# A change to a kernel

A Trainium2 kernel in raw Bass. Each change is traced through the code before it is run; then its result is given, and at the end why.

## The inputs

The reference program's inputs, by name, type and shape:

~~~text
x: float32 [12500, 256]
src: int32 [200000]
dst: int32 [200000]
L0_gnn_W_neigh: float32 [256, 256]
L0_gnn_W_self: float32 [256, 256]
L0_gnn_b_self: float32 [256]
L1_gnn_W0: float32 [256, 256]
L1_gnn_al0: float32 [4, 64]
L1_gnn_ar0: float32 [4, 64]
L1_gnn_b0: float32 [256]
L1_gnn_W1: float32 [256, 256]
L1_gnn_al1: float32 [4, 64]
L1_gnn_ar1: float32 [4, 64]
L1_gnn_b1: float32 [256]
~~~

## The kernel

This version passes the check below. Parts that the changes do not touch are left out, as marked.

~~~python
from contextlib import ExitStack
from dataclasses import dataclass
import concourse.bass as bass
from concourse import mybir
F32 = mybir.dt.float32
I32 = mybir.dt.int32
ACT = mybir.ActivationFunctionType
ALU = mybir.AluOpType
AX = mybir.AxisListType
P = 128
NODES, D, EDGES = 12500, 256, 200000
HEADS, HD = 4, 64
NT = -(-NODES // P)
NPAD = NT * P
NTAB = NPAD + 2 * P
LAST_ROWS = NODES - (NT - 1) * P
CT = 16
CE = CT * P
SLOTS = 3
NCH = -(-EDGES // CE)
# ... lines 21 to 25 left out
QUADS, QT = 4, 4
QE = QT * P
ROWS = HEADS * CT
TURN = 1024
AW = HEADS * (HD + 1)
ROW = AW + HEADS
ACC_TILES = NT + 2
GROUP, HALF = 14, 7
NG = NT // GROUP
# ... lines 35 to 39 left out
PAD_NODE = NPAD - 1
REC = 2 * CT + 2 * QUADS
# ... lines 42 to 56 left out
        return self.by(-1)
def gnn_kernel(nc, x, src, dst, w_neigh, w_self, b_self,
               w0, al0, ar0, b0, w1, al1, ar1, b1, out):
    ctx = ExitStack()
    with ctx:
        def sb(name, shape, dt=F32):
            return ctx.enter_context(nc.sbuf_tensor(name, shape, dt))
        def pb(name, shape):
# ... lines 65 to 80 stand in the diff
        h0_tab = dram("h0_tab", (NPAD, D))
        z_tab = dram("z_tab", (NTAB, ROW))
        x1_tab = dram("x1_tab", (NTAB, D))
        hin_tab = dram("hin_tab", (NTAB, D))
        rec_tab = dram("rec_tab", (NCH + 1, P, REC), I32)
        pen_rows = dram("pen_rows", (NCH, HEADS, CT, P + 2))
        chain_tab = dram("chain_tab", (NCH, 2 * CT))
        base_tab = dram("base_tab", (NCH, QUADS), I32)
        turn_tab = dram("turn_tab", (NCH, QUADS), I32)
# ... lines 90 to 97 left out
        base_row = sb("base_row", [1, (NCH + 1) * QUADS], I32)
        rounds_i = sb("rounds_i", [1, 2], I32)
        ident = sb("ident", [P, P])
        lanes = sb("lanes", [P, P])
        lane_col = sb("lane_col", [P, 1])
        tile_mask = sb("tile_mask", [ROWS, CT])
        head_mask = sb("head_mask", [ROWS, HEADS])
        head_rows = sb("head_rows", [HEADS, ROWS])
        first_rows = sb("first_rows", [ROWS, HEADS])
        one_c = sb("one_c", [P, 1])
        eps_c = sb("eps_c", [P, 1])
        w_self_neigh = sb("w_self_neigh", [P, 4, D])
        wsT, wnT = w_self_neigh[:, 0:2, :], w_self_neigh[:, 2:4, :]
# ... lines 111 to 117 left out
        wz = [sb(f"wz{i}", [P, 2, D + 2 * HEADS]) for i in range(2)]
        attn = [sb(f"attn{i}", [P, 2, 2 * HEADS]) for i in range(2)]
        bias = [sb(f"bias{i}", [P, D]) for i in range(3)]
# ... lines 121 to 126 left out
        pen = soft_buf(ROWS, SLOTS * (P + 2)).rearrange("p (s c) -> p s c", s=SLOTS)
# ... lines 128 to 142 left out
        stats = sb("stats", [P, GROUP, 6])
        mvg = sb("mvg", [P, GROUP, 2])
        rstd = sb("rstd", [P, GROUP])
        nbias = sb("nbias", [P, GROUP])
# ... lines 147 to 159 left out
        flat = slots[:, :, :, :].rearrange("p a b c -> p (a b c)")
        H = HALF * D
        in_a = flat[:, 0:2 * H].rearrange("p (s t d) -> p s t d", s=2, t=HALF)
        in_b = flat[:, 2 * H:4 * H].rearrange("p (s t d) -> p s t d", s=2, t=HALF)
        z_out = flat[:, 4 * H:4 * H + 2 * HALF * ROW].rearrange("p (s t d) -> p s t d", s=2, t=HALF)
        hot = onehot[:, :, :, :].rearrange("p a b c -> p (a b c)")
# ... lines 166 to 168 left out
        accf = acc[:, :]
        def loop(eng, start, end):
            return nc.Fori(start, end, engines=bass.OrderedEngineSet([eng.engine]), hint_back_edge=True)
        def acc_cols(tile, lo, n):
            return accf[:, bass.ds(tile * AW + lo, n)]
        pair = [pb(f"pair{i}", [P, 2, 512]) for i in range(2)]
        banks = [pair[i // 2][:, i % 2, :] for i in range(BANKS)]
        ps_x = pb("ps_x", [P, 512])
        ps_w = pb("ps_w", [P, 512])
# ... lines 178 to 184 left out
        pool_turn = sem("pool_turn")
        dve_turn = sem("dve_turn")
        pe_turn = sem("pe_turn")
        sp_turn = sem("sp_turn")
# ... lines 189 to 193 left out
        d_i = edge_buf(CE + 2, I32)
        s_i = edge_buf(CE, I32)
        d_f = edge_buf(CE + 2)
        s_f = edge_buf(CE)
        start_f = edge_buf(CE + 1)
        pen_f = edge_buf(CE + 1)
        ch_f = edge_buf(2 * CT)
        lane_ei = edge_buf(CE, I32)
        over_i = edge_buf(CE, I32)
        b_turn = edge_buf(QUADS, I32)
        turn_f = edge_buf(CE)
        lane_f = edge_buf(CE)
        b_first = edge_buf(QUADS, I32)
        b_last = edge_buf(QUADS, I32)
        span_i = edge_buf(QUADS, I32)
        span_f = edge_buf(QUADS)
# ... lines 210 to 228 stand in the diff
                pool.memset(ident[:, :], 0.0)
                pool.memset(er_nodes[:, :], 0.0)
                pool.memset(base_row[:, NCH * QUADS:], 0)
                pool.memset(one_c[:, :], 1.0)
                pool.memset(eps_c[:, :], LN_EPS)
                pool.memset(zero_c[:, :], 0.0)
                pool.iota(cap_i, [[1, NCH]], base=-1, channel_multiplier=0)
# ... lines 236 to 324 stand in the diff
                                                       w[:, a, b * P:b * P + P], ident[:, :])
                    last.then_inc(s_wt, 1)
                    if kind == "Z":
                        pe.wait_ge(s_wc, n + 1)
                        if to:
                            pe.wait_ge(s_mk, to)
                        for a in range(2):
                            for b in range(2):
# ... lines 333 to 342 stand in the diff
                    ins.then_inc(s_ev, 1)
                    dve.wait_ge(s_ev, step[0])
                V.tensor_copy(s_f, s_i)
                V.tensor_single_scalar(b_first, d_i[:, 1:1 + CE:QE], 7, op=ALU.logical_shift_right)
                V.tensor_single_scalar(b_turn, d_i[:, 1:1 + CE:QE], P - 1, op=ALU.bitwise_and)
                firsts = d_i[:, 1:1 + CE:QE]
                V.tensor_tensor(span_i, d_last, firsts, ALU.subtract)
# ... lines 350 to 355 left out
                V.tensor_scalar(pen_f, start_f, NEG, None, ALU.mult)
                V.tensor_tensor(ch_f[:, 0:CT], d_f[:, P:CE + 1:P], d_f[:, 0:CE:P], ALU.not_equal)
                then(V.tensor_tensor(ch_f[:, CT:2 * CT], d_f[:, 1:CE + 1:P], d_f[:, P + 1:CE + 2:P], ALU.not_equal))
                V.tensor_scalar(ch_f, ch_f, NEG, None, ALU.mult)
                V.tensor_single_scalar(b_last, span_i, 7, op=ALU.logical_shift_right)
                then(V.tensor_single_scalar(over_i, over_i, 7, op=ALU.logical_shift_right))
                V.tensor_copy(span_f, b_last)
# ... lines 363 to 420 stand in the diff
                    to, done = ((rec_stage_i[:, 0:NCH, 0:CT], s_sT), (rec_stage[:, 0:NCH, CT:2 * CT], s_dT))[j % 2]
                    V.tensor_copy(to[:, :, j // 2],
                                  pair[j % 2][:, 0, 0:NCH]).then_inc(done, 1)
# ... lines 424 to 431 stand in the diff
                for w, op in enumerate((ALU.is_le, ALU.is_gt)):
                    V.tensor_scalar(rec_stage[:, 0:NCH, 2 * CT + w:REC:2],
                                    turn_bf.rearrange("p (c q) -> p c q", q=QUADS),
                                    lane_col[:, 0:1], None, op).then_inc(s_side, 1)
                row = [0]
                def then(ins):
# ... lines 438 to 444 stand in the diff
                keep = rows[:, 6 * P:6 * P + 4]
                V.memset(twos, float(PAIRS))
                V.memset(upto[0][:, 0:1], 0.0)
                V.memset(upto[1][:, 0:1], 0.0)
                for m in range(PAIRS):
                    V.memset(slot_row[:, PAIRS * NCH + m:PAIRS * NCH + m + 1], NT + m)
                then(V.tensor_copy(cap, cap_i))
# ... lines 452 to 462 left out
                then(V.tensor_scalar(rounds_i[:, 1:2], left[:, 0:1], 1.0, None, ALU.add))
                for m in range(PAIRS):
                    for i in range(2):
                        to = (ready, last_row[:, m:PAIRS * NCH:PAIRS])[i]
                        then(V.tensor_tensor(room, upto[i][:, 1:], upto[i][:, 0:NCH], ALU.subtract))
                        then(V.tensor_scalar(room, room, float(m), None, ALU.is_gt))
                        then(V.tensor_scalar(to, upto[i][:, 0:NCH], float(-NT), None, ALU.add))
# ... lines 470 to 573 stand in the diff
            def sm(n, count=None):
                s[n] = (stage_sem(f"agg_{n}") if count is None else
                        [stage_sem(f"agg_{n}{i}") for i in range(count)])
            for n in ("onehot", "sums", "added", "wz0", "base"):
                sm(n)
            sm("rec", UNROLL)
            s["rows"] = [sem(f"{name}_rows{i}") for i in range(SLOTS)]
# ... lines 581 to 597 left out
            with nc.Block() as block:
                @block.vector
                def _(dve):
                    if not gat:
                        nc.vector.memset(slots[:, :, :, D:D + 1], 1.0)
                        nc.vector.memset(node_z[:, :, :], 1.0)
                    else:
                        nc.vector.memset(er_x[:, :], 0.0)
                @block.gpsimd
                def _(pool):
                    pool.memset(carry[:, :], NEG)
# ... lines 609 to 627 left out
            def x1_load(sp, tiles):
                for m in range(PAIRS):
                    sp.dma_start(node_in[:, m, :], tile_rows(x1_tab, tiles[m])).then_inc(s["node_xin"], 16)
# ... lines 631 to 748 left out
            with nc.Fori(0, rounds if gat else sage_rounds) as rnd:
# ... lines 750 to 772 left out
                        def load(g, c, peeled, last=False, ahead=True):
                            n = g.n + c
                            k = slot(c)
                            if not peeled:
                                sp.wait_ge(s["added"], 2 * (g.q + QUADS * (c - SLOTS + 1)))
                            if ahead:
                                record_load(n + SLOTS, (c + SLOTS) % UNROLL)
                            if gat:
                                if not peeled:
                                    sp.wait_ge(s["weights"], g.n + c - (SLOTS - 1))
                                sp.dma_start(pen[:, k, :], pen_rows[bass.ds(n, 1), :, :, :]
                                             .rearrange("c h t p -> (c h t) p")).then_inc(s["tables"][k], 16)
                                sp.dma_start(chain_pen[:, k, :], chain_tab[bass.ds(n, 1), :]
                                             .broadcast_to([HEADS, 2 * CT])).then_inc(s["tables"][k], 16)
                            else:
                                self_load(g, c, peeled, last)
# ... lines 789 to 1311 left out
                with nc.Block() as block:
                    @block.vector
                    def _(dve):
# ... lines 1315 to 1322 left out
                        V.tensor_copy(base_row[:, 0:NCH * QUADS], row_f).then_inc(b0_, 1)
                        if not gat:
                            row_n = in_a[0:1, 1, 0:2, :].rearrange("p t d -> p (t d)")
                            V.tensor_scalar(left[:, 0:1], left[:, 0:1], 1.0, None, ALU.subtract).then_inc(b0_, 1)
# ... lines 1327 to 1329 left out
                            for m in range(PAIRS):
                                V.tensor_scalar(row_n[:, m:PAIRS * NCH:PAIRS], last_row[:, m:PAIRS * NCH:PAIRS],
                                                left[:, 1:2], float(NT + m), ALU.mult, ALU.add).then_inc(b0_, 1)
# ... lines 1333 to 1335 left out
                    def _(pool):
                        pool.memset(carry[:, :], NEG)
                        pool.inc_swdge_sem(s["rows"], [16 * CT * u for u in USES], mode="sub")
                clear_stage_sems()
            ends_at = [DONE + m for m in range(PAIRS)]
            s_back = sem(f"{name}_back")
            with nc.Block() as block:
                @block.gpsimd
                def _(pool):
                    pool.iota(lane_i, [[1, P]], base=0, channel_multiplier=0).then_inc(s_back, 1)
                    pool.wait_ge(s_back, 1)
                    pool.tensor_copy(lanes[:, :], lane_i)
                @block.sync
                def _(sp):
                    sp.dma_start(base_row[:, 0:NCH * QUADS], base_tab.rearrange("c q -> (c q)").unsqueeze(0)).then_inc(s_back_d, 16)
                    if not gat:
                        x1_load(sp, ends_at)
                        x1_h_store(sp, 0, ends_at)
                        z_store(sp, 0, ends_at)
                        sp.wait_ge(s["node_xout"], 16 * PAIRS)
                        node_stored(sp, 1)
                    sp.wait_ge(s_back_d, 16 * back_count[0])
                if not gat:
                    @block.vector
                    def _(dve):
                        means(dve, 0, ends_at, True)
                        x1_norm(dve, 0)
                        z_tails(dve, 0, ends_at)
                    @block.tensor
                    def _(pe):
                        mean_transposes(pe, 0, True)
                        mean_products(pe, 0, True)
                        h_transposes(pe, 0)
                        z_products(pe, 0)
                    @block.scalar
                    def _(act):
                        mean_copy(act, 0, True)
                        norm_std(act, 0)
                        norm_relu(act, 0, True)
                        h_copy(act, 0)
                        z_copies(act, 0, True)
            if not gat:
                clear_stage_sems()
        s_back_d = sem("s_back_d")
# ... lines 1380 to 1385 stand in the diff
            s_load = [stage_sem(f"node_load{i}") for i in range(2)]
            s_x1l = [stage_sem(f"node_x1load{i}") for i in range(2)]
            s_hout = [stage_sem(f"node_hout{i}") for i in range(2)]
            s_zout = [stage_sem(f"node_zout{i}") for i in range(2)]
            z_w = None if final else wz[layer]
            ahead = 3
            elu_ahead = ahead - 2 if final else ahead - 1
# ... lines 1393 to 1399 left out
            def lhs_copy(eng, g, j, first):
# ... lines 1401 to 1404 left out
                to, of = lhs[:, j % 2, 0:D], pair[j % 2][:, 0, 0:D]
                (nc.vector.tensor_copy(to, of) if norm else
                 nc.scalar.activation(to, of, ACT.Copy)).then_inc(s["cp"], 1)
            if not norm:
                with nc.Block() as block:
                    @block.vector
                    def _(dve):
                        sums = accf.rearrange("p (t h d) -> p t h d", h=HEADS, d=HD + 1)[:, 0:NT, :, HD]
                        inv = w_inv[:, :].rearrange("p (t h) -> p t h", h=HEADS)
                        nc.vector.tensor_scalar(inv, sums, 1e-30, None, ALU.max).then_inc(s["den"], 1)
                        dve.wait_ge(s["den"], 1)
                        nc.vector.reciprocal(w_inv[:, :], w_inv[:, :])
            with nc.Block() as block:
                @block.sync
                def _(sp):
                    def load(g, half):
                        half_load(sp, x1_tab if norm else hin_tab, in_a, g, half, s_load[half], False)
# ... lines 1422 to 1424 left out
                    def store(g, half, last=False):
# ... lines 1426 to 1431 left out
                        if not final:
                            sp.dma_start(store_rows(hin_tab, g, half), in_b[:, half, :, :]).then_inc(s_hout[half], 16)
                            sp.wait_ge(s["zel"], g * GROUP + half * HALF + HALF)
                            sp.wait_ge(s["z"], g * GROUP + half * HALF + HALF)
                            sp.dma_start(store_rows(z_tab, g, half), z_out[:, half, :, :]).then_inc(s_zout[half], 16)
                        elif not last:
                            sp.dma_start(store_rows(out, g, half), v).then_inc(s_hout[half], 16)
                            load_x1(g + 1, half)
                        elif half == 0:
                            sp.dma_start(store_rows(out, g, half), v).then_inc(s_hout[half], 16)
# ... lines 1442 to 1604 left out
                    def _(pool):
                        with loop(pool, 0, NG) as g:
                            for half in range(2):
                                add_bias(pool, g, half)
# ... lines 1609 to 1642 left out
                    def _(pool):
                        if norm:
                            pool.memset(accf[:, :], 0.0)
                        else:
                            with loop(pool, 0, NG) as g:
                                for half in range(2):
                                    add_bias(pool, g, half)
# ... lines 1650 to 1654 left out
                def _(pool):
                    pool.memset(accf[:, cut:], 0.0)
                @block.vector
                def _(dve):
                    nc.vector.memset(accf[:, 0:cut], 0.0)
# ... lines 1660 to 1664 left out
            def _(dve):
                nc.vector.memset(z_out, 1.0).then_inc(s_ones, 1)
# ... lines 1667 to 1674 left out
def kernel(**inputs):
# ... lines 1676 to 1680 left out
    for name in _INS:
        a = np.ascontiguousarray(inputs[name])
        arrays[f"in_{name}"] = a
        args.append(nc.dram_tensor(f"in_{name}", a.shape, mybir.dt.from_np(a.dtype), kind="ExternalInput").ap())
    args.append(nc.dram_tensor("out", (NODES, D), F32, kind="ExternalOutput").ap())
# ... lines 1686 to 1688 left out
~~~

## The check

Each version is built for the chip and then run in the instruction-level simulator with its race detector on. The run must end, and the outputs must be finite and agree with the reference within bounds. A version can fail by a data race, a semaphore race, a deadlock, NaN or inf, wrong values, a read of memory that it has not written, or a refusal by the build. The simulator fills memory that was never written with NaN and refuses most reads of bytes that still belong to an earlier tile.

## Change 1, to the kernel above

~~~diff
--- before.py
+++ after.py
@@ -65,16 +65,20 @@
             return ctx.enter_context(nc.psum_tensor(name, shape, F32))
         def sem(name):
             return ctx.enter_context(nc.semaphore(name))
-        shared = {}
+        shared, taken = [], {}
         def stage_sem(name):
-            if name not in shared:
-                shared[name] = sem(name)
-            return shared[name]
+            if name not in taken:
+                if len(taken) == len(shared):
+                    shared.append(sem(f"stage{len(taken)}_{name}"))
+                taken[name] = shared[len(taken)]
+            return taken[name]
+        def next_stage():
+            taken.clear()
         def clear_stage_sems():
             with nc.Block() as block:
                 @block.sync
                 def _(sp):
-                    for handle in shared.values():
+                    for handle in shared:
                         sp.sem_clear(handle)
         def dram(name, shape, dt=F32):
             return nc.dram_tensor(name, shape, dt, kind="Internal").ap()
@@ -210,19 +214,61 @@
         span_m = edge_buf(1)
         d_last = edge_buf(QUADS, I32)
         whole, rest = EDGES // CE, EDGES % CE
-        s_pad = sem("s_pad")
-        s_eload = sem("s_eload")
-        s_ev = sem("s_ev")
-        s_estore = sem("s_estore")
-        s_masks = sem("s_masks")
-        s_wload = sem("s_wload")
-        s_wzero = sem("s_wzero")
-        raw = [in_a[:, i, :, :].rearrange("p t d -> p (t d)")[:, 0:2 * D]
-               .rearrange("p (c d) -> p c d", c=2) for i in range(2)]
-        wT = in_b[:, 0, :, :].rearrange("p t d -> p (t d)")[:, 0:2 * D].rearrange("p (c d) -> p c d", c=2)
-        lane_i = in_b[:, 1, 0, 0:P].bitcast(I32)
-        lane_ci = in_b[:, 1, 1, 0:1].bitcast(I32)
-        cap_i = in_b[0:1, 1, 2, 0:NCH].bitcast(I32)
+        s_pad = stage_sem("pad")
+        s_eload = stage_sem("eload")
+        s_ev = stage_sem("ev")
+        s_estore = stage_sem("estore")
+        s_masks = stage_sem("masks")
+        s_wload = stage_sem("wload")
+        s_wzero = stage_sem("wzero")
+        s_ident = stage_sem("ident")
+        s_mk = stage_sem("mk")
+        s_wt = stage_sem("wt")
+        s_wc = stage_sem("wc")
+        s_wv = stage_sem("wv")
+        s_e2 = stage_sem("e2")
+        s_eT = stage_sem("eT")
+        s_sT = stage_sem("sT")
+        s_dT = stage_sem("dT")
+        s_sp = stage_sem("sp")
+        s_src = stage_sem("src")
+        s_side = stage_sem("side")
+        s_row = stage_sem("row")
+        s_pen = stage_sem("pen")
+        s_x = [stage_sem(f"xload{i}") for i in range(4)]
+        s_h0 = [stage_sem(f"h0out{i}") for i in range(4)]
+        s_xz = stage_sem("xz")
+        s_bn = stage_sem("bn")
+        s_agg = stage_sem("agg")
+        s_std = stage_sem("std")
+        s_rs = stage_sem("rs")
+        s_relu = stage_sem("relu")
+        WLOADS = 7 + 4 * HEADS
+        EDGE_STEPS = 6
+        HALVES = 2 * NG
+        ring = flat[:, 0:4 * H].rearrange("p (s t d) -> p s t d", s=4, t=HALF)
+        raw = [hot[:, i * 2 * D:(i + 1) * 2 * D].rearrange("p (c d) -> p c d", c=2) for i in range(2)]
+        wT = hot[:, 4 * D:6 * D].rearrange("p (c d) -> p c d", c=2)
+        lane_i = hot[:, 6 * D:6 * D + P].bitcast(I32)
+        lane_ci = hot[:, 6 * D + P:6 * D + P + 1].bitcast(I32)
+        cap_i = hot[0:1, 6 * D + P + 1:6 * D + P + 1 + NCH].bitcast(I32)
+        turn_b = hot[:, 7 * D:7 * D + NCH * QUADS]
+        turn_bf = hot[:, 7 * D + NCH * QUADS:7 * D + 2 * NCH * QUADS]
+        jobs = [("T", raw[0], wsT), ("T", raw[1], wnT), ("Z", wz[0], 0), ("Z", wz[1], 1)]
+        rec_stage = flat[:, 4 * H:4 * H + (NCH + 1) * REC].rearrange("p (c w) -> p c w", w=REC)
+        rec_stage_i = flat[:, 4 * H:4 * H + (NCH + 1) * REC].bitcast(I32).rearrange("p (c w) -> p c w", w=REC)
+        def half_load(sp, tab, buf, g, half, done, rows_limit):
+            if rows_limit:
+                full = (NT - HALF) * P
+                n = (HALF - 1) * P
+                sp.dma_start(buf[:, half, 0:HALF - 1, :],
+                             tab[full:full + n, :].rearrange("(t p) d -> p t d", p=P)).then_inc(done, 16)
+                sp.dma_start(buf[0:LAST_ROWS, half, HALF - 1, :], tab[full + n:NODES, :]).then_inc(done, 16)
+            else:
+                v = tab[bass.ds((g * 2 + half) * HALF * P, HALF * P), :]
+                sp.dma_start(buf[:, half, :, :], v.rearrange("(t p) d -> p t d", p=P)).then_inc(done, 16)
+        def store_rows(tab, g, half):
+            return tab[bass.ds((g * 2 + half) * HALF * P, HALF * P), :].rearrange("(t p) d -> p t d", p=P)
         with nc.Block() as block:
             @block.gpsimd
             def _(pool):
@@ -236,89 +282,136 @@
                 pool.iota(lane_ci, [[1, 1]], base=0, channel_multiplier=1).then_inc(s_masks, 1)
                 pool.iota(lane_i, [[1, P]], base=0, channel_multiplier=0).then_inc(s_masks, 1)
                 pool.wait_ge(s_masks, 2)
-                pool.tensor_copy(lane_col[:, :], lane_ci)
+                pool.tensor_copy(lane_col[:, :], lane_ci).then_inc(s_ident, 1)
                 pool.affine_select(out=ident[:, :], in_=ident[:, :], compare_op=ALU.not_equal, fill=1.0,
-                                   base=0, pattern=[[-1, P]], channel_multiplier=1)
-                pool.tensor_copy(lanes[:, :], lane_i)
-            @block.vector
-            def _(dve):
-                nc.vector.memset(attn[0][:, :, :], 0.0).then_inc(s_wzero, 1)
-                nc.vector.memset(attn[1][:, :, :], 0.0).then_inc(s_wzero, 1)
-                nc.vector.memset(d_i, PAD_NODE).then_inc(s_pad, 1)
-                nc.vector.memset(d_last, PAD_NODE).then_inc(s_pad, 1)
-                nc.vector.memset(s_i, 0).then_inc(s_pad, 1)
-                dve.wait_ge(s_pad, 1)
-                nc.vector.memset(d_i[0:1, 0:1], -1).then_inc(s_pad, 1)
+                                   base=0, pattern=[[-1, P]], channel_multiplier=1).then_inc(s_ident, 1)
+                pool.tensor_copy(lanes[:, :], lane_i).then_inc(s_ident, 1)
+                pool.wait_ge(s_ev, EDGE_STEPS + 2)
+                pool.wait_ge(s_eT, 2 * CT + 1)
+                pool.wait_ge(s_estore, 48)
+                pool.wait_ge(s_pen, 16 * 3 * HEADS)
+                pool.memset(accf, 0.0).then_inc(s_xz, 1)
             @block.sync
             def _(sp):
-                n = 0
-                for w, to in ((w_self, raw[0]), (w_neigh, raw[1]),
-                              (w0, wz[0][:, :, 0:D]), (w1, wz[1][:, :, 0:D])):
-                    sp.dma_start(to, w.rearrange("(c p) d -> p c d", p=P)).then_inc(s_wload, 16)
-                    n += 16
-                for i, b in enumerate((b_self, b0, b1)):
-                    sp.dma_start(bias[i][:, :], b.unsqueeze(0).broadcast_to([P, D])).then_inc(s_wload, 16)
-                    n += 16
-                sp.wait_ge(s_wzero, 2)
-                with nc.allow_non_contiguous_dma(reason="columns of the attention vectors, once"):
-                    for i, pairs in enumerate(((al0, ar0), (al1, ar1))):
-                        for j, a in enumerate(pairs):
-                            for h in range(HEADS):
-                                lo = (h % 2) * HD
-                                c = j * HEADS + h
-                                sp.dma_start(attn[i][lo:lo + HD, h // 2, c:c + 1],
-                                             a[h, :].unsqueeze(1)).then_inc(s_wload, 16)
-                                n += 16
-                sp.wait_ge(s_pad, 4)
-                rows = bass.AP(tensor=dst.tensor, offset=CE - 1, ap=[[CE, whole - 1], [1, CE + 2]])
-                sp.dma_start(d_i[1:whole, :], rows).then_inc(s_eload, 16)
-                sp.dma_start(d_i[0:1, 1:CE + 2], dst[0:CE + 1].unsqueeze(0)).then_inc(s_eload, 16)
-                sp.dma_start(d_i[whole:whole + 1, 0:rest + 1],
-                             dst[whole * CE - 1:EDGES].unsqueeze(0)).then_inc(s_eload, 16)
-                sp.dma_start(s_i[0:whole, :], src[0:whole * CE].rearrange("(c e) -> c e", e=CE)).then_inc(s_eload, 16)
-                sp.dma_start(s_i[whole:whole + 1, 0:rest], src[whole * CE:EDGES].unsqueeze(0)).then_inc(s_eload, 16)
-                with nc.allow_non_contiguous_dma(reason="an edge per quad, once"):
-                    sp.dma_start(d_last[0:whole, :], bass.AP(tensor=dst.tensor, offset=QE - 1,
-                                                             ap=[[CE, whole], [QE, QUADS]])).then_inc(s_eload, 16)
-                    sp.dma_start(d_last[whole:whole + 1, 0:rest // QE],
-                                 bass.AP(tensor=dst.tensor, offset=whole * CE + QE - 1,
-                                         ap=[[CE, 1], [QE, rest // QE]])).then_inc(s_eload, 16)
-                sp.dma_start(d_last[whole:whole + 1, rest // QE:rest // QE + 1],
-                             dst[EDGES - 1:EDGES].unsqueeze(0)).then_inc(s_eload, 16)
-                sp.wait_ge(s_eload, 128)
-                sp.wait_ge(s_wload, n)
-        s_mk = sem("s_mk")
-        s_wt = sem("s_wt")
-        s_wc = sem("s_wc")
-        s_wv = sem("s_wv")
-        jobs = [("T", raw[0], wsT), ("T", raw[1], wnT), ("Z", wz[0], 0), ("Z", wz[1], 1)]
-        with nc.Block() as block:
-            @block.vector
-            def _(dve):
-                sq = ident[0:ROWS, 0:ROWS]
-                nc.vector.tensor_reduce(out=tile_mask[:, :], in_=sq.rearrange("p (h t) -> p t h", h=HEADS),
-                                        axis=AX.X, op=ALU.add)
-                nc.vector.tensor_reduce(out=head_mask[:, :], in_=sq.rearrange("p (h t) -> p h t", h=HEADS),
-                                        axis=AX.X, op=ALU.add)
-                nc.vector.tensor_copy(head_rows[:, :].rearrange("p (h t) -> p h t", h=HEADS),
-                                      ident[0:HEADS, 0:HEADS].unsqueeze(2).broadcast_to([HEADS, HEADS, CT]))
-                nc.vector.tensor_copy(first_rows[:, :],
-                                      sq.rearrange("p (h t) -> p h t", h=HEADS)[:, :, 0])
-                for n, (kind, _, to) in enumerate(jobs):
-                    dve.wait_ge(s_wt, n + 1)
-                    if n >= 3:
-                        dve.wait_ge(s_wv, n - 2)
-                    view = (to if kind == "T" else wT)[:, :, :]
-                    nc.vector.tensor_copy(view.rearrange("p c d -> p (c d)"), ps_x[:, :]).then_inc(s_wc, 1)
-                    if kind == "Z":
-                        dve.wait_ge(s_wv, to + 1)
-                        nc.vector.tensor_copy(wz[to][:, :, D:D + 2 * HEADS],
-                                              ps_w[:, 0:16].rearrange("p (c a) -> p c a", c=2)).then_inc(s_mk, 1)
+                def half_of(tab, i):
+                    return tab[i * HALF * P:(i + 1) * HALF * P, :].rearrange("(t p) d -> p t d", p=P)
+                def x_load(i):
+                    to, done = ring[:, i % 4, :, :], s_x[i % 4]
+                    if i < HALVES - 1:
+                        sp.dma_start(to, half_of(x, i)).then_inc(done, 16)
+                    else:
+                        n = (HALF - 1) * P
+                        sp.dma_start(to[:, 0:HALF - 1, :], x[i * HALF * P:i * HALF * P + n, :]
+                                     .rearrange("(t p) d -> p t d", p=P)).then_inc(done, 16)
+                        sp.dma_start(to[0:LAST_ROWS, HALF - 1, :], x[i * HALF * P + n:NODES, :]).then_inc(done, 16)
+                def edge_loads():
+                    sp.wait_ge(s_pad, 4)
+                    rows = bass.AP(tensor=dst.tensor, offset=CE - 1, ap=[[CE, whole - 1], [1, CE + 2]])
+                    sp.dma_start(d_i[1:whole, :], rows).then_inc(s_eload, 16)
+                    sp.dma_start(d_i[0:1, 1:CE + 2], dst[0:CE + 1].unsqueeze(0)).then_inc(s_eload, 16)
+                    sp.dma_start(d_i[whole:whole + 1, 0:rest + 1],
+                                 dst[whole * CE - 1:EDGES].unsqueeze(0)).then_inc(s_eload, 16)
+                    sp.dma_start(s_i[0:whole, :], src[0:whole * CE].rearrange("(c e) -> c e", e=CE)).then_inc(s_eload, 16)
+                    sp.dma_start(s_i[whole:whole + 1, 0:rest], src[whole * CE:EDGES].unsqueeze(0)).then_inc(s_eload, 16)
+                    with nc.allow_non_contiguous_dma(reason="an edge per quad, once"):
+                        sp.dma_start(d_last[0:whole, :], bass.AP(tensor=dst.tensor, offset=QE - 1,
+                                                                 ap=[[CE, whole], [QE, QUADS]])).then_inc(s_eload, 16)
+                        sp.dma_start(d_last[whole:whole + 1, 0:rest // QE],
+                                     bass.AP(tensor=dst.tensor, offset=whole * CE + QE - 1,
+                                             ap=[[CE, 1], [QE, rest // QE]])).then_inc(s_eload, 16)
+                    sp.dma_start(d_last[whole:whole + 1, rest // QE:rest // QE + 1],
+                                 dst[EDGES - 1:EDGES].unsqueeze(0)).then_inc(s_eload, 16)
+                def weight_loads():
+                    for w, to in ((w_self, raw[0]), (w_neigh, raw[1]),
+                                  (w0, wz[0][:, :, 0:D]), (w1, wz[1][:, :, 0:D])):
+                        sp.dma_start(to, w.rearrange("(c p) d -> p c d", p=P)).then_inc(s_wload, 16)
+                    for i, b in enumerate((b_self, b0, b1)):
+                        sp.dma_start(bias[i][:, :], b.unsqueeze(0).broadcast_to([P, D])).then_inc(s_wload, 16)
+                    sp.wait_ge(s_wzero, 2)
+                    with nc.allow_non_contiguous_dma(reason="columns of the attention vectors, once"):
+                        for i, pairs in enumerate(((al0, ar0), (al1, ar1))):
+                            for j, a in enumerate(pairs):
+                                for h in range(HEADS):
+                                    lo = (h % 2) * HD
+                                    c = j * HEADS + h
+                                    sp.dma_start(attn[i][lo:lo + HD, h // 2, c:c + 1],
+                                                 a[h, :].unsqueeze(1)).then_inc(s_wload, 16)
+                def frame_stores():
+                    sp.wait_ge(s_ev, EDGE_STEPS + 2)
+                    sp.dma_start(base_tab, b_first).then_inc(s_estore, 16)
+                    sp.dma_start(turn_tab, b_turn).then_inc(s_estore, 16)
+                    sp.dma_start(chain_tab, ch_f).then_inc(s_estore, 16)
+                def frame_loads():
+                    sp.wait_ge(s_estore, 48)
+                    sp.dma_start(base_row[:, 0:NCH * QUADS],
+                                 base_tab.rearrange("c q -> (c q)").unsqueeze(0)).then_inc(s_e2, 16)
+                    sp.dma_start(turn_b.bitcast(I32), turn_tab.rearrange("c q -> (c q)").unsqueeze(0)
+                                 .broadcast_to([P, NCH * QUADS])).then_inc(s_e2, 16)
+                def pen_stores():
+                    pv = pen_f[:, 0:CE].rearrange("c (t p) -> c t p", p=P)
+                    for h in range(HEADS):
+                        sp.dma_start(pen_rows[:, h, :, 0:P], pv).then_inc(s_pen, 16)
+                        with nc.allow_non_contiguous_dma(reason="a column per tile, once"):
+                            for col in (P, P + 1):
+                                sp.dma_start(pen_rows[:, h, :, col:col + 1],
+                                             pen_f[:, P:CE + 1:P].unsqueeze(2)).then_inc(s_pen, 16)
+                def record_store():
+                    sp.wait_ge(s_sT, CT + 1)
+                    sp.wait_ge(s_dT, CT)
+                    sp.wait_ge(s_side, 2)
+                    sp.dma_start(rec_tab.rearrange("c p w -> p c w"), rec_stage_i).then_inc(s_src, 16)
+                for i in range(4):
+                    x_load(i)
+                edge_loads()
+                weight_loads()
+                between = {1: frame_stores, 2: frame_loads, 4: pen_stores, 8: record_store}
+                for i in range(HALVES):
+                    sp.wait_ge(s_relu, HALF * i + HALF)
+                    sp.dma_start(half_of(h0_tab, i), ring[:, i % 4, :, :]).then_inc(s_h0[i % 4], 16)
+                    if 1 <= i and i + 3 < HALVES:
+                        sp.wait_ge(s_h0[(i - 1) % 4], 16 * ((i - 1) // 4) + 16)
+                        x_load(i + 3)
+                    if i in between:
+                        between[i]()
+                sp.wait_ge(s_xz, 1)
+                for tab in (x1_tab, hin_tab):
+                    sp.dma_start(tab[NPAD:NTAB, :].rearrange("(t p) d -> p t d", p=P),
+                                 accf[:, 0:2 * D].rearrange("p (t d) -> p t d", t=2)).then_inc(s_src, 16)
+                for i in range(4):
+                    sp.wait_ge(s_h0[i], 16 * ((HALVES - 1 - i) // 4) + 16)
+                sp.wait_ge(s_src, 48)
+            @block.scalar
+            def _(act):
+                act.wait_ge(s_masks, 2)
+                for i in range(HALVES):
+                    t0 = i % 2 * HALF
+                    act.wait_ge(s_agg, HALF * i + HALF)
+                    nc.scalar.activation(rstd[:, t0:t0 + HALF], mvg[:, t0:t0 + HALF, 1], ACT.Sqrt,
+                                         bias=eps_c[:, 0:1]).then_inc(s_std, 1)
+                    act.wait_ge(s_rs, 2 * i + 2)
+                    for j in range(HALF):
+                        nc.scalar.activation(ring[:, i % 4, j, :], ring[:, i % 4, j, :], ACT.Relu,
+                                             bias=nbias[:, t0 + j:t0 + j + 1],
+                                             scale=rstd[:, t0 + j:t0 + j + 1]).then_inc(s_relu, 1)
             @block.tensor
             def _(pe):
+                pe.wait_ge(s_ident, 3)
+                pe.wait_ge(s_ev, EDGE_STEPS + 2)
+                for j in range(2 * CT):
+                    t = j // 2
+                    buf = (s_f, lane_f)[j % 2]
+                    lo = t * P
+                    if j >= 2:
+                        pe.wait_ge((s_sT, s_dT)[j % 2], j // 2 + 1 - j % 2)
+                    nc.tensor.transpose(pair[j % 2][:, 0, 0:NCH], buf[:, lo:lo + P],
+                                        ident[0:NCH, 0:NCH]).then_inc(s_eT, 1)
+                nc.tensor.transpose(ps_x[0:1, 0:NCH], span_m, ident[0:NCH, 0:NCH]).then_inc(s_eT, 1)
                 for n, (kind, w, to) in enumerate(jobs):
                     if n:
                         pe.wait_ge(s_wc, n)
+                    else:
+                        pe.wait_ge(s_sp, 1)
+                        pe.wait_ge(s_wload, 16 * WLOADS)
                     for a in range(2):
                         for b in range(2):
                             last = nc.tensor.transpose(ps_x[:, b * D + a * P:b * D + a * P + P],
@@ -333,10 +426,42 @@
                                 last = nc.tensor.matmul(ps_w[:, a * 8:a * 8 + 8], wT[:, b, a * P:a * P + P],
                                                         attn[to][:, b, :], start=(b == 0), stop=(b == 1))
                         last.then_inc(s_wv, 1)
-        with nc.Block() as block:
             @block.vector
             def _(dve):
                 V = nc.vector
+                def half_stats(i):
+                    t0 = i % 2 * HALF
+                    dve.wait_ge(s_x[i % 4], 16 * (i // 4) + 16 + (16 if i == HALVES - 1 else 0))
+                    for j in range(HALF):
+                        V.bn_stats(stats[:, t0 + j, :], ring[:, i % 4, j, :]).then_inc(s_bn, 1)
+                    dve.wait_ge(s_bn, HALF * i + HALF)
+                    for j in range(HALF):
+                        V.bn_aggr(mvg[:, t0 + j, :], stats[:, t0 + j, :]).then_inc(s_agg, 1)
+                    dve.wait_ge(s_std, i + 1)
+                    V.reciprocal(rstd[:, t0:t0 + HALF], rstd[:, t0:t0 + HALF]).then_inc(s_rs, 1)
+                    dve.wait_ge(s_rs, 2 * i + 1)
+                    V.scalar_tensor_tensor(out=nbias[:, t0:t0 + HALF], in0=mvg[:, t0:t0 + HALF, 0], scalar=-1.0,
+                                           in1=rstd[:, t0:t0 + HALF], op0=ALU.mult, op1=ALU.mult).then_inc(s_rs, 1)
+                V.memset(d_i, PAD_NODE).then_inc(s_pad, 1)
+                V.memset(d_last, PAD_NODE).then_inc(s_pad, 1)
+                V.memset(s_i, 0).then_inc(s_pad, 1)
+                dve.wait_ge(s_pad, 1)
+                V.memset(d_i[0:1, 0:1], -1).then_inc(s_pad, 1)
+                V.memset(attn[0][:, :, :], 0.0).then_inc(s_wzero, 1)
+                V.memset(attn[1][:, :, :], 0.0).then_inc(s_wzero, 1)
+                half_stats(0)
+                half_stats(1)
+                dve.wait_ge(s_ident, 3)
+                sq = ident[0:ROWS, 0:ROWS]
+                nc.vector.tensor_reduce(out=tile_mask[:, :], in_=sq.rearrange("p (h t) -> p t h", h=HEADS),
+                                        axis=AX.X, op=ALU.add)
+                nc.vector.tensor_reduce(out=head_mask[:, :], in_=sq.rearrange("p (h t) -> p h t", h=HEADS),
+                                        axis=AX.X, op=ALU.add)
+                nc.vector.tensor_copy(head_rows[:, :].rearrange("p (h t) -> p h t", h=HEADS),
+                                      ident[0:HEADS, 0:HEADS].unsqueeze(2).broadcast_to([HEADS, HEADS, CT]))
+                nc.vector.tensor_copy(first_rows[:, :],
+                                      sq.rearrange("p (h t) -> p h t", h=HEADS)[:, :, 0])
+                dve.wait_ge(s_eload, 128)
                 step = [0]
                 def then(ins):
                     step[0] += 1
@@ -363,58 +488,10 @@
                 then(V.tensor_copy(turn_f, over_i))
                 then(V.tensor_copy(lane_f, lane_ei))
                 V.scalar_tensor_tensor(out=lane_f, in0=turn_f, scalar=-float(TURN), in1=lane_f,
-                                       op0=ALU.mult, op1=ALU.subtract)
-                V.tensor_reduce(out=span_m, in_=span_f, axis=AX.X, op=ALU.max)
-        s_e2 = sem("s_e2")
-        s_eT = sem("s_eT")
-        s_sT = sem("s_sT")
-        s_dT = sem("s_dT")
-        s_sp = sem("s_sp")
-        s_src = sem("s_src")
-        s_side = sem("s_side")
-        s_row = sem("s_row")
-        rec_stage = flat[:, 4 * H:4 * H + (NCH + 1) * REC].rearrange("p (c w) -> p c w", w=REC)
-        rec_stage_i = flat[:, 4 * H:4 * H + (NCH + 1) * REC].bitcast(I32).rearrange("p (c w) -> p c w", w=REC)
-        with nc.Block() as block:
-            @block.sync
-            def _(sp):
-                pv = pen_f[:, 0:CE].rearrange("c (t p) -> c t p", p=P)
-                n = 0
-                for h in range(HEADS):
-                    sp.dma_start(pen_rows[:, h, :, 0:P], pv).then_inc(s_estore, 16)
-                    with nc.allow_non_contiguous_dma(reason="a column per tile, once"):
-                        for col in (P, P + 1):
-                            sp.dma_start(pen_rows[:, h, :, col:col + 1],
-                                         pen_f[:, P:CE + 1:P].unsqueeze(2)).then_inc(s_estore, 16)
-                    n += 48
-                sp.dma_start(chain_tab, ch_f).then_inc(s_estore, 16)
-                sp.dma_start(base_tab, b_first).then_inc(s_estore, 16)
-                sp.dma_start(turn_tab, b_turn).then_inc(s_estore, 16)
-                sp.wait_ge(s_estore, n + 48)
-                row = base_tab.rearrange("c q -> (c q)").unsqueeze(0)
-                sp.dma_start(base_row[:, 0:NCH * QUADS], row).then_inc(s_e2, 16)
-                sp.dma_start(in_a[:, 0, 0:2, :].rearrange("p t d -> p (t d)")[:, 0:NCH * QUADS].bitcast(I32),
-                             turn_tab.rearrange("c q -> (c q)").unsqueeze(0)
-                             .broadcast_to([P, NCH * QUADS])).then_inc(s_e2, 16)
-                sp.wait_ge(s_e2, 32)
-                sp.wait_ge(s_sT, CT + 1)
-                sp.wait_ge(s_dT, CT)
-                sp.wait_ge(s_side, 2)
-                sp.dma_start(rec_tab.rearrange("c p w -> p c w"), rec_stage_i).then_inc(s_src, 16)
-            @block.tensor
-            def _(pe):
-                for j in range(2 * CT):
-                    t = j // 2
-                    buf = (s_f, lane_f)[j % 2]
-                    lo = t * P
-                    if j >= 2:
-                        pe.wait_ge((s_sT, s_dT)[j % 2], j // 2 + 1 - j % 2)
-                    nc.tensor.transpose(pair[j % 2][:, 0, 0:NCH], buf[:, lo:lo + P],
-                                        ident[0:NCH, 0:NCH]).then_inc(s_eT, 1)
-                nc.tensor.transpose(ps_x[0:1, 0:NCH], span_m, ident[0:NCH, 0:NCH]).then_inc(s_eT, 1)
-            @block.vector
-            def _(dve):
-                V = nc.vector
+                                       op0=ALU.mult, op1=ALU.subtract).then_inc(s_ev, 1)
+                V.tensor_reduce(out=span_m, in_=span_f, axis=AX.X, op=ALU.max).then_inc(s_ev, 1)
+                half_stats(2)
+                half_stats(3)
                 V.memset(rec_stage_i[:, NCH, :], 0).then_inc(s_sT, 1)
                 for j in range(2 * CT):
                     dve.wait_ge(s_eT, j + 1)
@@ -424,8 +501,20 @@
                 dve.wait_ge(s_eT, 2 * CT + 1)
                 V.tensor_reduce(out=old[0:1, 0:1], in_=ps_x[0:1, 0:NCH], axis=AX.X, op=ALU.max).then_inc(s_sp, 1)
                 dve.wait_ge(s_sp, 1)
-                turn_b = in_a[:, 0, 0:2, :].rearrange("p t d -> p (t d)")[:, 0:NCH * QUADS]
-                turn_bf = in_a[:, 1, 0:2, :].rearrange("p t d -> p (t d)")[:, 0:NCH * QUADS]
+                half_stats(4)
+                half_stats(5)
+                for n, (kind, _, to) in enumerate(jobs):
+                    dve.wait_ge(s_wt, n + 1)
+                    if n >= 3:
+                        dve.wait_ge(s_wv, n - 2)
+                    view = (to if kind == "T" else wT)[:, :, :]
+                    nc.vector.tensor_copy(view.rearrange("p c d -> p (c d)"), ps_x[:, :]).then_inc(s_wc, 1)
+                    if kind == "Z":
+                        dve.wait_ge(s_wv, to + 1)
+                        nc.vector.tensor_copy(wz[to][:, :, D:D + 2 * HEADS],
+                                              ps_w[:, 0:16].rearrange("p (c a) -> p c a", c=2)).then_inc(s_mk, 1)
+                half_stats(6)
+                half_stats(7)
                 dve.wait_ge(s_e2, 32)
                 V.tensor_copy(turn_bf, turn_b.bitcast(I32)).then_inc(s_sp, 1)
                 dve.wait_ge(s_sp, 2)
@@ -438,7 +527,7 @@
                     row[0] += 1
                     ins.then_inc(s_row, 1)
                     dve.wait_ge(s_row, row[0])
-                rows = in_a[0:1, 1, 2:6, :].rearrange("p t d -> p (t d)")
+                rows = hot[0:1, 2688:2688 + 7 * P]
                 twos, cap, ready = (rows[:, i * P:i * P + NCH] for i in range(3))
                 upto = [rows[:, (3 + i) * P:(3 + i) * P + NCH + 1] for i in range(2)]
                 room = rows[:, 5 * P:5 * P + NCH]
@@ -470,104 +559,13 @@
                         then(V.tensor_tensor(to, to, room, ALU.mult))
                     then(V.tensor_scalar(ready, ready, keep[:, 2:3], float(NT + m), ALU.mult, ALU.add))
                     then(V.tensor_copy(slot_row[:, m:PAIRS * NCH:PAIRS], ready))
-        def half_load(sp, tab, buf, g, half, done, rows_limit):
-            if rows_limit:
-                full = (NT - HALF) * P
-                n = (HALF - 1) * P
-                sp.dma_start(buf[:, half, 0:HALF - 1, :],
-                             tab[full:full + n, :].rearrange("(t p) d -> p t d", p=P)).then_inc(done, 16)
-                sp.dma_start(buf[0:LAST_ROWS, half, HALF - 1, :], tab[full + n:NODES, :]).then_inc(done, 16)
-            else:
-                v = tab[bass.ds((g * 2 + half) * HALF * P, HALF * P), :]
-                sp.dma_start(buf[:, half, :, :], v.rearrange("(t p) d -> p t d", p=P)).then_inc(done, 16)
-        def store_rows(tab, g, half):
-            return tab[bass.ds((g * 2 + half) * HALF * P, HALF * P), :].rearrange("(t p) d -> p t d", p=P)
-        s_x = [sem(f"s_xload{i}") for i in range(2)]
-        s_xz = sem("s_xz")
-        s_h0 = [sem(f"s_h0out{i}") for i in range(2)]
-        s_bn = sem("s_bn")
-        s_agg = sem("s_agg")
-        s_std = sem("s_std")
-        s_rs = sem("s_rs")
-        s_relu = sem("s_relu")
-        with nc.Block() as block:
-            @block.gpsimd
-            def _(pool):
-                pool.memset(in_a[:, :, :, :], 0.0).then_inc(s_xz, 1)
-                pool.memset(accf, 0.0).then_inc(s_xz, 1)
-            @block.sync
-            def _(sp):
-                sp.wait_ge(s_xz, 1)
-                def load(g, half, last=False):
-                    half_load(sp, x, in_a, g, half, s_x[half], last)
-                def store(g, half):
-                    sp.wait_ge(s_relu, g * GROUP + half * HALF + HALF)
-                    sp.dma_start(store_rows(h0_tab, g, half), in_b[:, half, :, :]).then_inc(s_h0[half], 16)
-                load(0, 0)
-                load(0, 1)
-                with loop(sp, 0, NG - 2) as g:
-                    for half in range(2):
-                        store(g, half)
-                        load(g + 1, half)
-                store(NG - 2, 0)
-                load(NG - 1, 0)
-                store(NG - 2, 1)
-                load(NG - 1, 1, last=True)
-                store(NG - 1, 0)
-                store(NG - 1, 1)
-                sp.wait_ge(s_h0[0], 16 * NG)
-                sp.wait_ge(s_h0[1], 16 * NG)
-                sp.wait_ge(s_xz, 2)
-                for tab in (x1_tab, hin_tab):
-                    sp.dma_start(tab[NPAD:NTAB, :].rearrange("(t p) d -> p t d", p=P),
-                                 accf[:, 0:2 * D].rearrange("p (t d) -> p t d", t=2)).then_inc(s_src, 16)
-                sp.wait_ge(s_src, 48)
-            @block.vector
-            def _(dve):
-                V = nc.vector
-                def half_stats(g, half, last=False):
-                    t0 = half * HALF
-                    dve.wait_ge(s_x[half], 16 * g + 16 + (16 if last else 0))
-                    for j in range(HALF):
-                        V.bn_stats(stats[:, t0 + j, :], in_a[:, half, j, :]).then_inc(s_bn, 1)
-                    dve.wait_ge(s_bn, g * GROUP + t0 + HALF)
-                    dve.sem_inc(dve_turn, 1)
-                    for j in range(HALF):
-                        V.bn_aggr(mvg[:, t0 + j, :], stats[:, t0 + j, :]).then_inc(s_agg, 1)
-                    dve.wait_ge(s_std, g * 2 + half + 1)
-                    V.reciprocal(rstd[:, t0:t0 + HALF], rstd[:, t0:t0 + HALF]).then_inc(s_rs, 1)
-                    dve.wait_ge(s_rs, g * 4 + half * 2 + 1)
-                    V.scalar_tensor_tensor(out=nbias[:, t0:t0 + HALF], in0=mvg[:, t0:t0 + HALF, 0], scalar=-1.0,
-                                           in1=rstd[:, t0:t0 + HALF], op0=ALU.mult, op1=ALU.mult).then_inc(s_rs, 1)
-                half_stats(0, 0)
-                half_stats(0, 1)
-                with loop(dve, 1, NG - 1) as g:
-                    for half in range(2):
-                        half_stats(g, half)
-                half_stats(NG - 1, 0)
-                half_stats(NG - 1, 1, last=True)
-            @block.scalar
-            def _(act):
-                def half_relu(g, half, wait_store):
-                    t0 = half * HALF
-                    act.wait_ge(s_agg, g * GROUP + t0 + HALF)
-                    nc.scalar.activation(rstd[:, t0:t0 + HALF], mvg[:, t0:t0 + HALF, 1], ACT.Sqrt,
-                                         bias=eps_c[:, 0:1]).then_inc(s_std, 1)
-                    act.wait_ge(s_rs, g * 4 + half * 2 + 2)
-                    if wait_store:
-                        act.wait_ge(s_h0[half], 16 * g)
-                    for j in range(HALF):
-                        nc.scalar.activation(in_b[:, half, j, :], in_a[:, half, j, :], ACT.Relu,
-                                             bias=nbias[:, t0 + j:t0 + j + 1],
-                                             scale=rstd[:, t0 + j:t0 + j + 1]).then_inc(s_relu, 1)
-                for half in range(2):
-                    half_relu(0, half, False)
-                with loop(act, 1, NG) as g:
-                    for half in range(2):
-                        half_relu(g, half, True)
+                for i in range(8, HALVES):
+                    half_stats(i)
+        clear_stage_sems()
         rounds = nc.values_load(rounds_i[0:1, 0:1], min_val=1, max_val=NT)
         sage_rounds = nc.values_load(rounds_i[0:1, 1:2], min_val=1, max_val=NT + 1)
         def aggregate(name, table, gat):
+            next_stage()
             width = ROW if gat else D
             cols_in = AW if gat else D + 1
             s = {}
@@ -1380,6 +1378,7 @@
         back_count = [1]
         aggregate("sage", h0_tab, False)
         def node_stage(name, norm, layer, final):
+            next_stage()
             s = {n: stage_sem(f"node_{n}") for n in
                  ("h", "tr", "cp", "mm", "z", "zel", "zer", "den", "rec", "div", "res", "bias", "neg", "exp",
                   "elu")}
~~~

### Trace

1. Hunks in order.
- Hunk 1: `shared` becomes a list indexed by position in `taken`. `next_stage()` empties `taken`, and the clear walks the whole list.
- Hunk 2: preparation semaphores become stage semaphores. Adds `ring` over `flat[:, 0:4*H]`. `raw`, `wT`, `lane_i`, `lane_ci`, `cap_i`, `turn_b` and `turn_bf` move into `hot`. `rec_stage`, `half_load` and `store_rows` move up.
- Hunk 3: the gpsimd tail, SP, ACT and PE programs merge into one Block.
- Hunk 4: one vector program begins, with `half_stats(i)`, the memsets and the masks.
- Hunks 5 to 7: edge frames, record transposes, weight jobs and scratch `rows` in `hot`, with `half_stats` interleaved.
- Hunk 8: the old x Block goes, including `dve.sem_inc(dve_turn, 1)` and `pool.memset(in_a…)`. A clear is added, and `next_stage()` in `aggregate`.
- Hunk 9: `next_stage()` in `node_stage`.

2. Sizes. NT=98, LAST_ROWS=84, NCH=98, NG=7, HALVES=14, H=1792. `ring` has four slots of 1792, ending at 7168. `rec_stage` runs 7168 to 7168+99*40=11128, so it is disjoint from the ring.

3. Does anything overlap inside `hot`? `raw` 0–1024, `wT` 1024–1536, `lane_i` 1536–1664, `lane_ci` 1664, `cap_i` 1665–1763, `turn_b` 1792–2184, `turn_bf` 2184–2576, `rows` 2688–3584. None overlap. The shape of `onehot` is left out, so its width cannot be confirmed.

4. Ring reuse. SP loads halves 0–3. At i=1 it waits `s_h0[0]` for 16 and issues `x_load(4)` into slot 0. At i=5 it waits `s_h0[0]` for 32 and loads 8. At i=10 it waits `s_h0[1]` for 48 and loads 13 into slot 1. Loads 0 to 13 are all issued, each after the store of the slot's former half. The store waits for `s_relu` at 7*i+7, so ACT has finished in place. Two transfers share one `s_x` only for half 13, where the wait is for all: 16*3+16+16=80, matching 1, 5, 9 (48) plus 32.

5. Does half 13 read unwritten rows, now that the `in_a` memset is gone? Slot 1, tile 6, rows 84–127 still hold half 9: a full load, then relu. The values are finite. The DVE read follows through relu(9), the `s_h0[1]` wait, the load and `s_x[1]`. These rows go to pad nodes 12500–12543, and pad edges carry source 0 from `V.memset(s_i, 0)`. Nothing unwritten is read.

6. Statistics buffers alternate by i%2. `bn_aggr` for i+2 overwrites `mvg` after `s_std` ≥ i+1 closed ACT's read. The next Sqrt overwrites `rstd` behind the relus of half i: its wait on `s_agg` follows DVE's wait for `s_std` ≥ i+2, whose Sqrt ACT issued after those relus. DVE rewrites `nbias` only after `s_std` ≥ i+3, behind those relus too. Same-engine reads of fresh results have waits: `s_bn` 7*i+7, and `s_rs` 2*i+1. ACT waits 2*i+2, which DVE's second increment supplies. `eps_c` precedes the iotas that raise `s_masks`.

7. Can the merged programs deadlock?
- DVE raises `s_pad` 4 and `s_wzero` 2 before any wait on SP except x loads already issued, so SP's edge and weight loads go on.
- SP i=0 needs half 0, i=1 needs half 1; both precede DVE's `s_eload` 128 wait, whose loads were issued earlier.
- `frame_stores` at i=1 needs `s_ev` 8, which DVE reaches without further SP help. Halves 2 and 3 are in the ring.
- At the transposes PE needs `s_ident` 3, three Pool increments, and `s_ev` 8. At j=2 it waits `s_sT` ≥ 2: memset plus first copy. At j=3 `s_dT` ≥ 1. At j=31 `s_dT` ≥ 15. All are supplied.
- Half 4's load comes at i=1 and half 5's at i=2, half 6's at i=3, half 7's at i=4, whose relu need (35) is half 4.
- `record_store` at i=8 needs `s_side` 2, raised before `half_stats(8)`. Half 8's load is at i=5, half 11's at i=8 before the between call. No cycle appears.

8. Counts. `WLOADS` = 7+16 = 23; transfers are 4+3+16 = 23. `s_eload` is eight transfers, 128. `s_estore` is three, 48. `s_pen` is 12 transfers, 192 = 16*3*4. `s_src` is one record plus two tables, 48. `s_eT` reaches 33. `EDGE_STEPS` should be the number of `then` calls: four print (`ch_f`, `over_i`, `turn_f`, `lane_f`) and lines 350–355 are left out, so two there would give 6.

9. Could Pool's `memset(accf)` destroy edge frames still being read? The definition of `edge_buf` is left out. The waits cover DVE's frame work (`s_ev`), PE's reads (`s_eT` 33), base, turn and chain stores (`s_estore` 48) and the `pen_f` stores (192). DVE's later code reads `turn_b`, `base_row` and PSUM, not an edge frame in the printed lines. Every printed reader is covered.

10. PSUM. PE writes `pair[0]` and `pair[1]` alternately, waiting for the copy that emptied each. `ps_x` takes the span transpose; DVE reads it after `s_eT` 33, and job 0 overwrites only after `s_sp` ≥ 1. Later jobs wait `s_wc` n. For job 3, PE waits `s_mk` 1 before `ps_w`, and DVE waits `s_wv` 1 before overwriting `wT`. Both sides are guarded.

11. `turn_b` arrives by `s_e2` 32, and `base_row` likewise. The DRAM reads in `frame_loads` follow `s_estore` 48, as the Trainium skill's page "DMA: Bandwidth & Descriptors" demands: one DMA reading another's output needs its completion wait. `cap_i` is written by Pool before the increments that make `s_ident` 3, which DVE waits for.

12. Is any increment open when the clear runs? x loads, `s_e2` and `s_eload` are waited by DVE, `s_wload` by PE, `s_pen` by Pool, `s_h0` by SP at 64, 64, 48, 48, and `s_src` at 48. Halves per slot are 4, 4, 3, 3: they match. The clear stands in its own later Block.

13. Removed `dve_turn` increments: fourteen are gone. No printed line waits on `dve_turn`; other uses are left out. It stays a small risk.

14. Positional sharing. After preparation everything is cleared; `aggregate` starts from zero and clears at each round's end, and once more after the sage tail. `node_stage` therefore starts clean. Is there a clear between a node stage and the next aggregate? Formerly distinct names protected this; now the same handles are reused, so a clear is essential. Lines 1650–1654 and 1660–1664 after the node work are left out. The printed lines neither show nor deny it.

15. Weighing. No printed line gives a fault. Remaining risks are the unseen clear after `node_stage` (wait met too early), `EDGE_STEPS`, and `dve_turn`. The riskiest new access is the in-place ring slot refilled by `x_load(i + 3)`, closed by `sp.wait_ge(s_h0[(i - 1) % 4], 16 * ((i - 1) // 4) + 16)`. The forecast is that this version passes.

Verdict before the run: it passes the check (chance of passing: 77 in 100).

### Result

The version passed the check. It also gave the right result on a Trainium2 chip.

## Why change 1 passed

A near version failed with a data race:

~~~text
RaceCondition: Single-core race (core 0)
READ(eps_c) without proper synchronization with prior op WRITE(eps_c) which is Pool instruction #9, but this READ is only synchronized with Pool instructions through #4.
Prior Instruction I-56 :  PL Memset out=[dt.float32@eps_c_set:[[1, 128], [1, 1]]] mode=Const constant=925353388 
Current Instruction I-194 : ACT Activation wait:S[stage31_agg]>=7 out=[dt.float32@rstd_set:[[14, 128], [1, 7]]] in=[dt.float32@mvg_set+1:[[28, 128], [2, 7]], dt.float32@eps_c_set:[[1, 128], [1, 1]], 1, 0] func=ActivationFunctionType.Sqrt  update:S[stage32_std]++1
~~~

From that version to this one:

~~~diff
--- before.py
+++ after.py
@@ -290,5 +290,5 @@
                 pool.wait_ge(s_eT, 2 * CT + 1)
                 pool.wait_ge(s_estore, 48)
-                pool.wait_ge(s_pen, 16 * 3 * HEADS + 16)
+                pool.wait_ge(s_pen, 16 * 3 * HEADS)
                 pool.memset(accf, 0.0).then_inc(s_xz, 1)
             @block.sync
@@ -383,4 +383,5 @@
             @block.scalar
             def _(act):
+                act.wait_ge(s_masks, 2)
                 for i in range(HALVES):
                     t0 = i % 2 * HALF
~~~

The most exposed access is ACT's first Sqrt, which reads `eps_c` through `bias=eps_c[:, 0:1]`. Pool's `pool.memset(eps_c[:, :], LN_EPS)` now stands in the same Block. In the kernel before the change, the memset was in the first Block and the Sqrt in a later one, so the Block boundary ordered them.

The line that orders them now is `act.wait_ge(s_masks, 2)`. Both increments of `s_masks` sit on iotas that Pool issues after the memset. By the Trainium skill's GPSIMD page, each Q7 core takes up the next instruction only after its share of the last, and an instruction completes only when all eight are done. The full-height `lane_ci` iota therefore covers the memset on every core.

The near version lacks that wait. Its message names the pair: Pool's memset of `eps_c`, I-56, Pool instruction #9, and ACT's I-194. I-194 waits only for `S[stage31_agg]>=7`, raised by DVE's `bn_aggr`. DVE reaches that count in `half_stats(0)`, before its `dve.wait_ge(s_ident, 3)`, so nothing from Pool's new work is carried over; the message puts ACT's knowledge at Pool instruction #4.

The rule that fits the message: with no Block boundary between them, another engine's read needs a wait chain back to the write. This version passed the check and gave the right result on a chip.

The trace in hindsight. The forecast was right. The deciding point is in step 6, "`eps_c` precedes the iotas that raise `s_masks`", though it never quotes `act.wait_ge(s_masks, 2)`, and step 15 ranks the ring refill as the riskiest access instead. Step 8 left `EDGE_STEPS` open over lines 350–355, step 13 left other uses of `dve_turn`, step 14 the clear after `node_stage`, and steps 3 and 9 the unseen `onehot` and `edge_buf`. The pass shows that none of these broke the checked run, without printing the lines.

To carry over. When Blocks are merged, list each constant that another engine set up in the earlier Block, and find for each reader a wait that leads back to that write; a semaphore from a third engine that has not yet waited on the writer does not serve.
